# A change to a kernel

A Trainium2 kernel in raw Bass. Each change is traced through the code before it is run; then its result is given, and at the end why.

## The inputs

From the reference program:

~~~python
kernel_name = 'mk_dlrm_tower_d1_rec_r8_e3bb91'
~~~

The reference program's inputs, by name, type and shape:

~~~text
r_bottom_output: float32 [2048, 128]
ids: int32 [2048, 26]
tbl_0: float32 [125000, 128]
tbl_1: float32 [12500, 128]
tbl_2: float32 [12500, 128]
tbl_3: float32 [1000, 128]
tbl_4: float32 [1000, 128]
tbl_5: float32 [12500, 128]
tbl_6: float32 [1250, 128]
tbl_7: float32 [12500, 128]
tbl_8: float32 [12500, 128]
tbl_9: float32 [1000, 128]
tbl_10: float32 [1250, 128]
tbl_11: float32 [12500, 128]
tbl_12: float32 [12500, 128]
tbl_13: float32 [1000, 128]
tbl_14: float32 [1000, 128]
tbl_15: float32 [12500, 128]
tbl_16: float32 [1250, 128]
tbl_17: float32 [1000, 128]
tbl_18: float32 [1250, 128]
tbl_19: float32 [12500, 128]
tbl_20: float32 [1000, 128]
tbl_21: float32 [1000, 128]
tbl_22: float32 [1000, 128]
tbl_23: float32 [1000, 128]
tbl_24: float32 [1000, 128]
tbl_25: float32 [1000, 128]
W_top1: float32 [479, 512]
b_top1: float32 [512]
W_top2: float32 [512, 256]
b_top2: float32 [256]
W_top3: float32 [256, 1]
~~~

## The kernel

This version passes the check below.

~~~python
from contextlib import ExitStack
import concourse.bass as bass
from concourse import mybir
P = 128
D = 128
BATCH = 2048
TABLES = 26
SLOTS = TABLES + 1
BLOCK_TILES = 4
BLOCKS = BATCH // (P * BLOCK_TILES)
TILES = BLOCKS * BLOCK_TILES
BLOCK = P * BLOCK_TILES
HIDDEN1, HIDDEN2 = 512, 256
M1, M2 = HIDDEN1 // P, HIDDEN2 // P
ONEHOT = [3, 4, 9, 13, 14, 17, 20, 21]
ONEHOT_ROWS = 1000
CHUNKS = 8
ACT_CHUNK = 5
ROW_PARTS = ONEHOT_ROWS // CHUNKS
NH = len(ONEHOT)
GATHERED = [f for f in range(TABLES) if f not in ONEHOT]
NG = len(GATHERED)
SLOT_TABLES = GATHERED + ONEHOT
EXTRA = 4
EXTRA_TILES = 3
EXTRA_SAMPLES = P * EXTRA_TILES
FIRST_ONEHOT = ONEHOT + GATHERED[NG - EXTRA:]
GROUP = 4
GROUPS = -(-NG // GROUP)
SIZES = [min(GROUP, NG - GROUP * g) for g in range(GROUPS)]
BLOCK_GROUPS = BLOCK_TILES * GROUPS
LEFT = NG - EXTRA
FIRST_SIZES = [GROUP] * (GROUPS - 2) + [LEFT - GROUP * (GROUPS - 2) - 1, 1]
assert all(0 < n <= m for n, m in zip(FIRST_SIZES, SIZES))
RING = 2
QUADRANT = 32
GRAM = SLOTS - 1
TABLE_RING = 4
TABLES_AHEAD = TABLE_RING - 1
COLUMNS_FROM = [15, 19, 23, 11]
PAIR_TILES = 4
COLUMN_ROWS = [c + PAIR_TILES - 1 for c in COLUMNS_FROM]
ASIDE = 10
ASIDE_MOVES = [(7, 4, 10), (3, 4, 6), (1, 2, 2)]
FREE_ROW = QUADRANT * 3 + COLUMN_ROWS[3]
assert FREE_ROW + sum(n for _, _, n in ASIDE_MOVES) == P
K1 = PAIR_TILES + 1
F32 = mybir.dt.float32
F32R = mybir.dt.float32r
I32 = mybir.dt.int32
ALU = mybir.AluOpType
ACT = mybir.ActivationFunctionType
def dlrm_tower(nc, xT, ids, onehot_ids, row_numbers, gathered, onehot_tables, w1, b1, w2, b2, w3, out):
    with ExitStack() as ctx:
        def sb(name, shape, dt=F32):
            return ctx.enter_context(nc.sbuf_tensor(name, shape, dt))
        def psum(name, shape):
            return ctx.enter_context(nc.psum_tensor(name, shape, F32))
        def sem(name):
            return ctx.enter_context(nc.semaphore(name))
        identity = sb("identity", [P, P])
        index = [sb(f"index{h}", [P, 2 * NG], I32) for h in range(2)]
        rows = sb("rows", [P, RING, NG, D])
        features = sb("features", [P, BLOCK_TILES, P, SLOTS])
        bottom = sb("bottom", [P, BLOCK])
        bottom_hi = sb("bottom_hi", [P, BLOCK], F32R)
        bottom_lo = sb("bottom_lo", [P, BLOCK], F32R)
        row_number = sb("row_number", [P, CHUNKS + 2])
        distance = sb("distance", [P, BLOCK])
        table_raw = sb("table_raw", [P, 2, CHUNKS, D])
        table_hi = sb("table_hi", [P, TABLE_RING, CHUNKS, D], F32R)
        table_lo = sb("table_lo", [P, TABLE_RING, CHUNKS, D], F32R)
        wanted = sb("wanted", [P, 2, BLOCK], I32)
        pairs = sb("pairs", [P, 2, PAIR_TILES, P])
        aside = sb("aside", [P, 2, ASIDE, P])
        pairs_hi = sb("pairs_hi", [P, PAIR_TILES, BLOCK], F32R)
        pairs_lo = sb("pairs_lo", [P, PAIR_TILES, BLOCK], F32R)
        w1_hi = sb("w1_hi", [P, K1, HIDDEN1], F32R)
        w1_lo = sb("w1_lo", [P, K1, HIDDEN1], F32R)
        w2_hi = sb("w2_hi", [P, M1, HIDDEN2], F32R)
        w2_lo = sb("w2_lo", [P, M1, HIDDEN2], F32R)
        b1_sb = sb("b1_sb", [P, M1])
        b2_sb = sb("b2_sb", [P, M2])
        w3_sb = sb("w3_sb", [P, M2])
        h1 = sb("h1", [P, 2, BLOCK])
        y_sb = sb("y_sb", [1, BLOCK])
        onehot = sb("onehot", [P, CHUNKS, BLOCK], F32R)
        h1_hi = onehot[:, 0:M1]
        h1_lo = onehot[:, M1:2 * M1]
        h2 = aside[:, 1].rearrange("p c n -> p (c n)")[:, 0:M2 * BLOCK].rearrange("p (m n) -> p m n", m=M2)
        w1_raw = aside[:].rearrange("p r c n -> p (r c n)").rearrange("p (k n) -> p k n", k=K1)
        w2_raw = h1[:].rearrange("p r n -> p (r n)").rearrange("p (k n) -> p k n", k=M1)
        turned = psum("turned", [P, 2, GROUP, P])
        gram = psum("gram", [P, 2, P // 4, QUADRANT])
        acc = psum("acc", [P, 2, BLOCK])
        index_landed = [sem(f"index_landed{h}") for h in range(2)]
        rows_landed = [[sem(f"rows_landed{r}_{g}") for g in range(GROUPS)] for r in range(RING)]
        bottom_landed = sem("bottom_landed")
        raw_landed = [sem(f"raw_landed{r}") for r in range(2)]
        wanted_landed = [sem(f"wanted_landed{r}") for r in range(2)]
        w1_landed = sem("w1_landed")
        w2_landed = sem("w2_landed")
        small_landed = sem("small_landed")
        row_number_landed = sem("row_number_landed")
        aside_landed = [sem(f"aside_landed{r}") for r in range(2)]
        out_landed = sem("out_landed")
        identity_zero = sem("identity_zero")
        identity_ready = sem("identity_ready")
        transposed = sem("transposed")
        grammed = sem("grammed")
        onehot_used = sem("onehot_used")
        accumulated = sem("accumulated")
        turned_out = sem("turned_out")
        act_regrouped = sem("act_regrouped")
        acc_out = sem("acc_out")
        table_high = sem("table_high")
        distance_ready = sem("distance_ready")
        act_chunk_ready = sem("act_chunk_ready")
        weights_high = sem("weights_high")
        dve_regrouped = sem("dve_regrouped")
        table_split = sem("table_split")
        onehot_ready = sem("onehot_ready")
        weights_split = sem("weights_split")
        cleared = sem("cleared")
        slot0_ready = sem("slot0_ready")
        bottom_high = sem("bottom_high")
        bottom_split = sem("bottom_split")
        pairs_high = sem("pairs_high")
        pairs_split = sem("pairs_split")
        h1_high = sem("h1_high")
        h1_split = sem("h1_split")
        gate = {name: sem(f"gate_{name}") for name in ("sp", "pool", "act")}
        PRIME_TRANSPOSED = RING * GROUPS
        PRIME_TURNED = 2
        PRIME_GRAMMED = BLOCK_TILES
        PRIME_REGROUPED = 2
        PRIME_PAIRS = 2
        PRIME_H1 = 2
        PRIME_OUT = 16
        MLP_FILLS = M1 + M2 + 1
        ACT_QUADRANTS = (2, 3, 3, 3)
        def fills_before(b):
            return b * (NH + MLP_FILLS) + NH + EXTRA
        def fills_before_round(r):
            return 0 if isinstance(r, int) and r == 0 else fills_before(r - 1)
        def tables_of(r):
            return NH + EXTRA if isinstance(r, int) and r == 0 else NH
        def tables_before(r):
            return 0 if isinstance(r, int) and r == 0 else r * NH + EXTRA
        def landed(r, i):
            half = i % 2
            before = 0 if isinstance(r, int) and r == 0 else r * ((NH + 1 - half) // 2) + (EXTRA + 1 - half) // 2
            return 16 * (before + i // 2 + 1)
        def samples_of(r, i):
            return slice(0, BLOCK if i < NH else EXTRA_SAMPLES)
        def group_of(b, q, g):
            first = isinstance(b, int) and b == 0 and q < EXTRA_TILES
            sizes = FIRST_SIZES if first else SIZES
            return sum(sizes[:g]), sizes[g]
        def rows_count(b, q, g):
            if isinstance(b, int) and b == 0 and q < EXTRA_TILES:
                return 16 * FIRST_SIZES[g] * (q // 2 + 1)
            short = len(range(q % 2, EXTRA_TILES, 2))
            return 16 * (SIZES[g] * (2 * b + q // 2 + 1) - short * (SIZES[g] - FIRST_SIZES[g]))
        def at_least(eng, semaphore, count):
            if not (isinstance(count, int) and count <= 0):
                eng.wait_ge(semaphore, count)
        def gated(eng, name, semaphore, count):
            at_least(eng, semaphore, count)
            if not isinstance(count, int):
                eng.sem_inc(gate[name], 1)
        block = ctx.enter_context(nc.Block())
        @block.sync
        def _(sp):
            def load_raw(r, i):
                at_least(sp, table_split, tables_before(r) + (i - 1 if i >= 2 else 0))
                sp.dma_start(table_raw[0:ROW_PARTS, i % 2], onehot_tables[i].rearrange("(p c) d -> p c d", c=CHUNKS)
                             ).then_inc(raw_landed[i % 2], 16)
            def load_wanted(r, i):
                used = tables_before(r) + (i - 1 if i >= 2 else 0)
                gated(sp, "sp", onehot_ready, used * (CHUNKS - 1))
                gated(sp, "sp", act_chunk_ready, used)
                sp.dma_start(wanted[:, i % 2, :], onehot_ids[i:i + 1, bass.ds(r * BLOCK, BLOCK)].to_broadcast([P, BLOCK])
                             ).then_inc(wanted_landed[i % 2], 16)
            def load_bottom(b):
                gated(sp, "sp", bottom_split, b)
                sp.dma_start(bottom[:], xT[:, bass.ds(b * BLOCK, BLOCK)]).then_inc(bottom_landed, 16)
            def load_index(b, h):
                gated(sp, "sp", transposed, (b - 1) * BLOCK_GROUPS + (2 * h + 2) * GROUPS + PRIME_TRANSPOSED)
                sp.dma_start(index[h][:], ids[bass.ds(b, 1), h].rearrange("o p i -> (o p) i")).then_inc(
                    index_landed[h], 16)
            def move_aside(b, q):
                sp.wait_ge(act_regrouped, b * BLOCK_TILES + q + 1 + PRIME_REGROUPED)
                sp.wait_ge(dve_regrouped, b * BLOCK_TILES + q + 1 + PRIME_REGROUPED)
                row = FREE_ROW
                for c, columns, n in ASIDE_MOVES:
                    sp.dma_start(pairs[row:row + n, q % 2, 0:columns, :],
                                 aside[0:n, q % 2, c - 1:c - 1 + columns, :]).then_inc(aside_landed[q % 2], 16)
                    row += n
            sp.dma_start(index[0][:], ids[0, 0]).then_inc(index_landed[0], 16)
            load_wanted(0, 0)
            sp.dma_start(row_number[:], row_numbers).then_inc(row_number_landed, 16)
            load_raw(0, 1)
            load_wanted(0, 1)
            sp.dma_start(index[1][:], ids[0, 1]).then_inc(index_landed[1], 16)
            load_raw(0, 2)
            load_wanted(0, 2)
            load_raw(0, 3)
            for i in range(3, NH + EXTRA):
                load_wanted(0, i)
                if i == 3:
                    load_raw(0, 4)
                if i + 2 < NH + EXTRA:
                    load_raw(0, i + 2)
                if i == NH - 1:
                    load_bottom(0)
                if i == NH:
                    sp.dma_start(w1_raw, w1).then_inc(w1_landed, 16)
                if i == NH + 1:
                    sp.dma_start(w2_raw, w2).then_inc(w2_landed, 16)
                    for to, of in ((b1_sb, b1), (b2_sb, b2), (w3_sb, w3)):
                        sp.dma_start(to[:], of).then_inc(small_landed, 16)
            with sp.Fori(0, BLOCKS - 1) as b:
                for i in range(2):
                    load_raw(b + 1, i)
                    load_wanted(b + 1, i)
                load_index(b + 1, 0)
                load_bottom(b + 1)
                move_aside(b, 0)
                move_aside(b, 1)
                load_raw(b + 1, 2)
                move_aside(b, 2)
                load_raw(b + 1, 3)
                load_wanted(b + 1, 2)
                move_aside(b, 3)
                load_raw(b + 1, 4)
                load_index(b + 1, 1)
                for i in range(3, NH):
                    load_wanted(b + 1, i)
                    if i + 2 < NH:
                        load_raw(b + 1, i + 2)
            for q in range(BLOCK_TILES):
                move_aside(BLOCKS - 1, q)
            sp.wait_ge(out_landed, 16 * BLOCKS + PRIME_OUT)
        @block.gpsimd
        def _(pool):
            pool.memset(identity[:], 0.0).then_inc(identity_zero, 1)
            pool.wait_ge(identity_zero, 1)
            pool.affine_select(out=identity[:], in_=identity[:], compare_op=ALU.not_equal, fill=1.0,
                               base=0, pattern=[[-1, P]], channel_multiplier=1).then_inc(identity_ready, 1)
            def look_up_tile(b, q):
                if q % 2 == 0:
                    pool.wait_ge(index_landed[q // 2], b * 16 + 16)
                for g in range(GROUPS):
                    if g == 0:
                        gated(pool, "pool", transposed, b * BLOCK_GROUPS + q * GROUPS + 2)
                    if g == 2:
                        gated(pool, "pool", transposed, b * BLOCK_GROUPS + (q + 1) * GROUPS)
                    first, n = group_of(b, q, g)
                    for f in range(first, first + n):
                        at = (q % 2) * NG + f
                        pool.indirect_dma_start(
                            out=rows[:, q % RING, f, :], out_offset=None, in_=gathered[f],
                            in_offset=bass.IndirectOffsetOnAxis(ap=index[q // 2][:, at:at + 1], axis=0),
                        ).then_inc(rows_landed[q % RING][g], 16)
            for q in range(BLOCK_TILES):
                look_up_tile(0, q)
            with pool.Fori(1, BLOCKS) as b:
                for q in range(BLOCK_TILES):
                    look_up_tile(b, q)
        TURN_SAMPLES = 16
        TURN_TABLE = NH - GROUPS - 1
        TURN_STEPS = (1, 3)
        FIRST_TURNS = {2 + n: (n // GROUPS, n % GROUPS) for n in range(2 * GROUPS)}
        TURNS = {TURN_TABLE + g: (BLOCK_TILES, g) for g in range(GROUPS)}
        @block.tensor
        def _(pe):
            pe.sem_inc(transposed, PRIME_TRANSPOSED)
            pe.sem_inc(grammed, PRIME_GRAMMED)
            def transpose_group(b, q, g):
                n = q * GROUPS + g
                pe.wait_ge(rows_landed[q % RING][g], rows_count(b, q, g))
                pe.wait_ge(turned_out, b * BLOCK_GROUPS + n - 1 + PRIME_TURNED)
                first, size = group_of(b, q, g)
                for i in range(size):
                    last = pe.transpose(turned[:, n % 2, i, :], rows[:, q % RING, first + i, :], identity[:])
                last.then_inc(transposed, 1)
            def onehot_lookups(r):
                for i in range(tables_of(r)):
                    base = fills_before_round(r)
                    at_least(pe, acc_out, base if i == 0 else base + i - 1)
                    at_least(pe, table_split, tables_before(r) + i + 1)
                    samples = samples_of(r, i)
                    for c in range(CHUNKS):
                        if c != ACT_CHUNK:
                            pe.wait_ge(onehot_ready, (tables_before(r) + i) * (CHUNKS - 1) + c
                                       + (1 if c < ACT_CHUNK else 0))
                        else:
                            pe.wait_ge(act_chunk_ready, tables_before(r) + i + 1)
                        to, of = acc[:, i % 2, samples], onehot[0:ROW_PARTS, c, samples]
                        pe.matmul(to, table_hi[0:ROW_PARTS, i % TABLE_RING, c, :], of, start=(c == 0), stop=False)
                        last = pe.matmul(to, table_lo[0:ROW_PARTS, i % TABLE_RING, c, :], of,
                                         start=False, stop=(c == CHUNKS - 1))
                        if c < CHUNKS - 1:
                            last.then_inc(onehot_used, 1)
                        if c == CHUNKS // 2:
                            if isinstance(r, int):
                                if i in FIRST_TURNS:
                                    transpose_group(0, *FIRST_TURNS[i])
                            elif i in TURNS:
                                transpose_group(r - 1, *TURNS[i])
                    last.then_inc(accumulated, 1)
            def gram_tile(b, q, turn=None):
                pe.wait_ge(turned_out, b * BLOCK_GROUPS + (q + 1) * GROUPS + PRIME_TURNED)
                pe.wait_ge(act_regrouped, b * BLOCK_TILES + q - 1 + PRIME_REGROUPED)
                pe.wait_ge(dve_regrouped, b * BLOCK_TILES + q - 1 + PRIME_REGROUPED)
                for i in range(P):
                    at = QUADRANT * (i % 4)
                    last = pe.matmul(gram[at:at + GRAM, q % 2, i // 4, 0:GRAM],
                                     features[:, q, i, 0:GRAM], features[:, q, i, 1:SLOTS], start=True, stop=True)
                    if turn and (i + 1) % TURN_SAMPLES == 0 and (i + 1) // TURN_SAMPLES <= GROUPS:
                        turn((i + 1) // TURN_SAMPLES - 1)
                last.then_inc(grammed, 1)
            def product(to, w_hi, w_lo, x_hi, x_lo, first, last):
                pe.matmul(to, w_hi, x_hi, start=first, stop=False)
                pe.matmul(to, w_hi, x_lo, start=False, stop=False)
                return pe.matmul(to, w_lo, x_hi, start=False, stop=last)
            def mlp(b, fill, base, turn=None):
                pe.wait_ge(bottom_split, b + 1)
                for m in range(M1):
                    pe.wait_ge(acc_out, base + max(fill - 1, 0))
                    to = acc[:, fill % 2, :]
                    at = slice(m * P, (m + 1) * P)
                    for step, k in enumerate((PAIR_TILES, *range(PAIR_TILES))):
                        if k == 0 and m == 0:
                            pe.wait_ge(pairs_split, b * BLOCK_TILES + BLOCK_TILES + PRIME_PAIRS)
                        x_hi, x_lo = ((bottom_hi[:, :], bottom_lo[:, :]) if k == PAIR_TILES
                                      else (pairs_hi[:, k, :], pairs_lo[:, k, :]))
                        last = product(to, w1_hi[:, k, at], w1_lo[:, k, at], x_hi, x_lo,
                                       k == PAIR_TILES, k == PAIR_TILES - 1)
                        if turn and step in TURN_STEPS and m * len(TURN_STEPS) + TURN_STEPS.index(step) < GROUPS:
                            turn(m * len(TURN_STEPS) + TURN_STEPS.index(step))
                    last.then_inc(accumulated, 1)
                    fill += 1
                pe.wait_ge(acc_out, base + fill)
                at = [slice(m * P, (m + 1) * P) for m in range(M2)]
                for k, m in [(k, m) for ks in (range(M1 - 1), (M1 - 1,)) for m in range(M2) for k in ks]:
                    if m == 0:
                        pe.wait_ge(h1_split, b * M1 + k + 1 + PRIME_H1)
                    last = product(acc[:, (fill + m) % 2, :], w2_hi[:, k, at[m]], w2_lo[:, k, at[m]],
                                   h1_hi[:, k, :], h1_lo[:, k, :], k == 0, k == M1 - 1)
                    if k == M1 - 1:
                        last.then_inc(accumulated, 1)
                fill += M2
            def output_layer(fill, base):
                pe.wait_ge(acc_out, base + fill)
                for k in range(M2):
                    last = pe.matmul(acc[0:1, fill % 2, :], w3_sb[:, k:k + 1], h2[:, k, :],
                                     start=(k == 0), stop=(k == M2 - 1))
                last.then_inc(accumulated, 1)
            def first_gram(b, after_group1=None):
                def between(g):
                    transpose_group(b, 2, g)
                    if g == 1 and after_group1:
                        after_group1()
                pe.wait_ge(slot0_ready, b + 1)
                gram_tile(b, 0, between)
            def block_steps(b, more):
                gram_tile(b, 1, lambda g: transpose_group(b, 3, g))
                gram_tile(b, 2)
                gram_tile(b, 3)
                if more:
                    onehot_lookups(b + 1)
                    mlp(b, NH, fills_before(b), lambda g: transpose_group(b, BLOCK_TILES + 1, g))
                    first_gram(b + 1, lambda: output_layer(NH + MLP_FILLS - 1, fills_before(b)))
                else:
                    mlp(b, 0, fills_before(b))
                    output_layer(MLP_FILLS - 1, fills_before(b))
            pe.wait_ge(identity_ready, 1)
            onehot_lookups(0)
            pe.wait_ge(acc_out, NH + EXTRA)
            first_gram(0)
            pe.wait_ge(cleared, 1)
            pe.wait_ge(weights_split, 2)
            with pe.Fori(0, BLOCKS - 1) as b:
                block_steps(b, True)
            block_steps(BLOCKS - 1, False)
        def regroup(copy, q, quadrants):
            for s in quadrants:
                def of(n, c, columns):
                    return gram[QUADRANT * s:QUADRANT * s + n, q % 2, :, c - 1:c - 1 + columns].rearrange(
                        "f t k -> f k t")
                def to(t, start, n, columns):
                    return t[start:start + n, q % 2, 0:columns, :].rearrange("f k (t s) -> f s k t", s=4)[:, s]
                copy(to(aside, 0, ASIDE, ASIDE), of(ASIDE, 1, ASIDE))
                for j in range(4):
                    last = copy(to(pairs, QUADRANT * j, COLUMN_ROWS[j], PAIR_TILES),
                                of(COLUMN_ROWS[j], COLUMNS_FROM[j], PAIR_TILES))
            return last
        @block.scalar
        def _(act):
            act.sem_inc(turned_out, PRIME_TURNED)
            act.sem_inc(act_regrouped, PRIME_REGROUPED)
            act.sem_inc(out_landed, PRIME_OUT)
            def turned_group(b, q, g):
                if g == 0:
                    act.wait_ge(grammed, b * BLOCK_TILES + q + 1 - BLOCK_TILES + PRIME_GRAMMED)
                n = q * GROUPS + g
                act.wait_ge(transposed, b * BLOCK_GROUPS + n + 1 + PRIME_TRANSPOSED)
                first, size = group_of(b, q, g)
                nc.scalar.copy(
                    features[:, q % BLOCK_TILES, :, 1 + first:1 + first + size].rearrange("d b f -> d f b"),
                    turned[:, n % 2, 0:size, :]).then_inc(turned_out, 1)
            def turned_tile(b, q):
                for g in range(GROUPS):
                    turned_group(b, q, g)
            def regroup_tile(b, q):
                act.wait_ge(grammed, b * BLOCK_TILES + q + 1 + PRIME_GRAMMED)
                act.wait_ge(pairs_split, b * BLOCK_TILES + q - 1 + PRIME_PAIRS)
                regroup(nc.scalar.copy, q, range(ACT_QUADRANTS[q])).then_inc(act_regrouped, 1)
            def table_high_part(r, i):
                act.wait_ge(raw_landed[i % 2], landed(r, i))
                if i >= TABLE_RING:
                    act.wait_ge(accumulated, fills_before_round(r) + i + 1 - TABLE_RING)
                nc.scalar.copy(table_hi[0:ROW_PARTS, i % TABLE_RING], table_raw[0:ROW_PARTS, i % 2]).then_inc(
                    table_high, 1)
            def act_chunk(r, i):
                act.wait_ge(wanted_landed[i % 2], landed(r, i))
                samples = samples_of(r, i)
                at_least(act, act_chunk_ready, tables_before(r) + i)
                nc.scalar.activation(distance[0:ROW_PARTS, samples], wanted[0:ROW_PARTS, i % 2, samples], ACT.Abs,
                                     bias=row_number[0:ROW_PARTS, CHUNKS:CHUNKS + 1]).then_inc(distance_ready, 1)
                act.wait_ge(distance_ready, tables_before(r) + i + 1)
                if i >= 1:
                    act.wait_ge(onehot_used, (tables_before(r) + i - 1) * (CHUNKS - 1) + ACT_CHUNK + 1)
                nc.scalar.activation(onehot[0:ROW_PARTS, ACT_CHUNK, samples], distance[0:ROW_PARTS, samples], ACT.Relu,
                                     scale=-1.0, bias=row_number[0:ROW_PARTS, CHUNKS + 1:CHUNKS + 2]).then_inc(
                                         act_chunk_ready, 1)
            def onehot_out(r):
                for i in range(tables_of(r)):
                    if isinstance(r, int):
                        if i in FIRST_TURNS:
                            turned_group(0, *FIRST_TURNS[i])
                    elif i in TURNS:
                        turned_group(r - 1, *TURNS[i])
                    if i + 1 < tables_of(r):
                        act_chunk(r, i + 1)
                    act.wait_ge(accumulated, fills_before_round(r) + i + 1)
                    slot = 1 + (NG + i if i < NH else NG - EXTRA + i - NH)
                    samples = samples_of(r, i)
                    nc.scalar.copy(features[:, 0:samples.stop // P, :, slot].rearrange("d q b -> d (q b)"),
                                   acc[:, i % 2, samples]).then_inc(acc_out, 1)
                    if i + TABLES_AHEAD < tables_of(r):
                        table_high_part(r, i + TABLES_AHEAD)
            def mlp_out(b, fill, base, turned_of=None):
                for m in range(M1):
                    if turned_of:
                        for g in range(m * len(TURN_STEPS), min((m + 1) * len(TURN_STEPS), GROUPS)):
                            turned_of(g)
                    act.wait_ge(accumulated, base + fill + 1)
                    act.wait_ge(h1_split, b * M1 + m - 1 + PRIME_H1)
                    nc.scalar.activation(h1[:, m % 2, :], acc[:, fill % 2, :], ACT.Relu,
                                         bias=b1_sb[:, m:m + 1]).then_inc(acc_out, 1)
                    fill += 1
                for m in range(M2):
                    act.wait_ge(accumulated, base + fill + 1)
                    nc.scalar.activation(h2[:, m, :], acc[:, fill % 2, :], ACT.Relu,
                                         bias=b2_sb[:, m:m + 1]).then_inc(acc_out, 1)
                    fill += 1
            def output(b, fill, base):
                act.wait_ge(accumulated, base + fill + 1)
                act.wait_ge(out_landed, 16 * b + PRIME_OUT)
                nc.scalar.copy(y_sb[:], acc[0:1, fill % 2, :]).then_inc(acc_out, 1)
                gated(act, "act", acc_out, base + fill + 1)
                act.dma_start(out[:, bass.ds(b * BLOCK, BLOCK)], y_sb[:]).then_inc(out_landed, 16)
            def block_steps(b, more):
                for q in range(BLOCK_TILES):
                    regroup_tile(b, q)
                    if q == 0:
                        turned_tile(b, 3)
                    if more:
                        if q == 1:
                            act_chunk(b + 1, 0)
                        if q < TABLES_AHEAD:
                            table_high_part(b + 1, q)
                if more:
                    onehot_out(b + 1)
                    mlp_out(b, NH, fills_before(b), lambda g: turned_group(b, BLOCK_TILES + 1, g))
                    for g in range(GROUPS):
                        turned_group(b + 1, 2, g)
                        if g == 1:
                            output(b, NH + MLP_FILLS - 1, fills_before(b))
                else:
                    mlp_out(b, 0, fills_before(b))
                    output(b, MLP_FILLS - 1, fills_before(b))
            act.dma_start(table_raw[0:ROW_PARTS, 0], onehot_tables[0].rearrange("(p c) d -> p c d", c=CHUNKS)
                          ).then_inc(raw_landed[0], 16)
            table_high_part(0, 0)
            act.wait_ge(row_number_landed, 16)
            act_chunk(0, 0)
            for i in range(1, TABLES_AHEAD):
                table_high_part(0, i)
            onehot_out(0)
            act.wait_ge(w1_landed, 16)
            nc.scalar.copy(w1_hi[:], w1_raw).then_inc(weights_high, 1)
            act.wait_ge(w2_landed, 16)
            nc.scalar.copy(w2_hi[:], w2_raw).then_inc(weights_high, 1)
            turned_tile(0, 2)
            act.wait_ge(small_landed, 3 * 16)
            act.wait_ge(cleared, 1)
            act.wait_ge(weights_split, 2)
            with act.Fori(0, BLOCKS - 1) as b:
                block_steps(b, True)
            block_steps(BLOCKS - 1, False)
        @block.vector
        def _(dve):
            dve.sem_inc(dve_regrouped, PRIME_REGROUPED)
            dve.sem_inc(pairs_split, PRIME_PAIRS)
            dve.sem_inc(h1_split, PRIME_H1)
            def table_low_part(r, i):
                dve.wait_ge(table_high, tables_before(r) + i + 1)
                dve.tensor_tensor(table_lo[0:ROW_PARTS, i % TABLE_RING], table_raw[0:ROW_PARTS, i % 2],
                                  table_hi[0:ROW_PARTS, i % TABLE_RING], ALU.subtract).then_inc(table_split, 1)
            def onehot_chunk(r, i, c):
                if c == ACT_CHUNK:
                    return
                if c == 0:
                    dve.wait_ge(wanted_landed[i % 2], landed(r, i))
                if i >= 1:
                    if c < CHUNKS - 1:
                        dve.wait_ge(onehot_used, (tables_before(r) + i - 1) * (CHUNKS - 1) + c + 1)
                    else:
                        dve.wait_ge(accumulated, fills_before_round(r) + i)
                samples = samples_of(r, i)
                dve.tensor_scalar(onehot[0:ROW_PARTS, c, samples], wanted[0:ROW_PARTS, i % 2, samples],
                                  row_number[0:ROW_PARTS, c:c + 1], None, ALU.is_equal).then_inc(onehot_ready, 1)
            def onehots(r, i):
                for c in range(CHUNKS):
                    onehot_chunk(r, i, c)
                if TABLES_AHEAD <= i + 2 < tables_of(r):
                    table_low_part(r, i + 2)
            def fill_slot0(b):
                dve.wait_ge(bottom_landed, 16 * (b + 1))
                dve.tensor_copy(features[:, :, :, 0].rearrange("d q b -> d (q b)"), bottom[:]).then_inc(slot0_ready, 1)
            def split_bottom(b):
                dve.tensor_copy(bottom_hi[:], bottom[:]).then_inc(bottom_high, 1)
                dve.wait_ge(bottom_high, b + 1)
                dve.tensor_tensor(bottom_lo[:], bottom[:], bottom_hi[:], ALU.subtract).then_inc(bottom_split, 1)
            def regroup_tile(b, q):
                dve.wait_ge(grammed, b * BLOCK_TILES + q + 1 + PRIME_GRAMMED)
                dve.wait_ge(pairs_split, b * BLOCK_TILES + q - 1 + PRIME_PAIRS)
                regroup(dve.tensor_copy, q, range(ACT_QUADRANTS[q], 4)).then_inc(dve_regrouped, 1)
            def split_tile(b, q):
                dve.wait_ge(act_regrouped, b * BLOCK_TILES + q + 1 + PRIME_REGROUPED)
                dve.wait_ge(dve_regrouped, b * BLOCK_TILES + q + 1 + PRIME_REGROUPED)
                dve.wait_ge(aside_landed[q % 2], 16 * len(ASIDE_MOVES) * (2 * b + q // 2 + 1))
                at = slice(q * P, (q + 1) * P)
                dve.tensor_copy(pairs_hi[:, :, at], pairs[:, q % 2]).then_inc(pairs_high, 1)
                dve.wait_ge(pairs_high, b * BLOCK_TILES + q + 1)
                dve.tensor_tensor(pairs_lo[:, :, at], pairs[:, q % 2], pairs_hi[:, :, at],
                                  ALU.subtract).then_inc(pairs_split, 1)
            def split_h1(b, base):
                for m in range(M1):
                    dve.wait_ge(acc_out, base + m + 1)
                    dve.tensor_copy(h1_hi[:, m, :], h1[:, m % 2, :]).then_inc(h1_high, 1)
                    dve.wait_ge(h1_high, b * M1 + m + 1)
                    dve.tensor_tensor(h1_lo[:, m, :], h1[:, m % 2, :], h1_hi[:, m, :],
                                      ALU.subtract).then_inc(h1_split, 1)
            def block_steps(b, more):
                for q in range(BLOCK_TILES):
                    regroup_tile(b, q)
                    if more:
                        for c in range(3 * q, min(3 * q + 3, CHUNKS)):
                            onehot_chunk(b + 1, 0, c)
                    if 0 < q < 3:
                        split_tile(b, q - 1)
                    if more and q in LOW_PARTS:
                        for i in LOW_PARTS[q]:
                            table_low_part(b + 1, i)
                if more:
                    for c in range(CHUNKS):
                        onehot_chunk(b + 1, 1, c)
                    for i in range(2, TABLES_AHEAD + 1):
                        table_low_part(b + 1, i)
                    for i in range(2, NH):
                        onehots(b + 1, i)
                        if i in SPLIT_AFTER:
                            split_tile(b, SPLIT_AFTER[i])
                    split_h1(b, fills_before(b) + NH)
                    fill_slot0(b + 1)
                    split_bottom(b + 1)
                else:
                    split_tile(b, 2)
                    split_tile(b, 3)
                    split_h1(b, fills_before(b))
            LOW_PARTS = {1: (0,), 2: (1,)}
            SPLIT_AFTER = {2: 2, 4: 3}
            dve.memset(pairs[:], 0.0).then_inc(cleared, 1)
            dve.wait_ge(row_number_landed, 16)
            onehots(0, 0)
            for i in range(TABLES_AHEAD):
                table_low_part(0, i)
                if i == 1:
                    for c in range(CHUNKS):
                        onehot_chunk(0, 1, c)
            table_low_part(0, TABLES_AHEAD)
            for i in range(2, NH + EXTRA):
                onehots(0, i)
            fill_slot0(0)
            split_bottom(0)
            dve.wait_ge(weights_high, 2)
            dve.tensor_tensor(w1_lo[:], w1_raw, w1_hi[:], ALU.subtract).then_inc(weights_split, 1)
            dve.tensor_tensor(w2_lo[:], w2_raw, w2_hi[:], ALU.subtract).then_inc(weights_split, 1)
            dve.wait_ge(weights_split, 2)
            dve.wait_ge(cleared, 1)
            with dve.Fori(0, BLOCKS - 1) as b:
                block_steps(b, True)
            block_steps(BLOCKS - 1, False)
def layer1_rows():
    import numpy as np
    feature = [0] + [1 + t for t in SLOT_TABLES]
    number = {}
    for f in range(SLOTS):
        for g in range(f + 1, SLOTS):
            number[f, g] = number[g, f] = len(number) // 2
    at = np.full((P, PAIR_TILES), -1)
    for k in range(PAIR_TILES):
        for j in range(4):
            g = COLUMNS_FROM[j] + k
            for f in range(g):
                at[QUADRANT * j + f, k] = number[feature[f], feature[g]]
        row = FREE_ROW
        for c, columns, n in ASIDE_MOVES:
            if k < columns:
                for f in range(c + k):
                    at[row + f, k] = number[feature[f], feature[c + k]]
            row += n
    return at, len(number) // 2
def kernel(**inputs):
    import numpy as np
    import concourse.bacc as bacc
    from concourse.bass_utils import run_bass_kernel_spmd
    a = {name: np.asarray(v) for name, v in inputs.items()}
    at, pairs = layer1_rows()
    w1 = np.zeros((P, K1, HIDDEN1), np.float32)
    w1[:, :PAIR_TILES][at >= 0] = a["W_top1"][at[at >= 0]]
    w1[:, PAIR_TILES] = a["W_top1"][pairs:]
    row_numbers = np.arange(P * CHUNKS, dtype=np.float32).reshape(P, CHUNKS)
    row_numbers = np.concatenate([row_numbers, -row_numbers[:, ACT_CHUNK:ACT_CHUNK + 1], np.ones((P, 1), np.float32)], axis=1)
    arrays = {
        "in_xT": a["r_bottom_output"].T,
        "in_ids": a["ids"][:, GATHERED].reshape(BLOCKS, 2, 2, P, NG).transpose(0, 1, 3, 2, 4).reshape(BLOCKS, 2, P, 2 * NG),
        "in_onehot_ids": a["ids"][:, FIRST_ONEHOT].T,
        "in_row_numbers": row_numbers,
        "in_w1": w1,
        "in_b1": a["b_top1"].reshape(M1, P).T,
        "in_w2": a["W_top2"].reshape(M1, P, HIDDEN2).transpose(1, 0, 2),
        "in_b2": a["b_top2"].reshape(M2, P).T,
        "in_w3": a["W_top3"].reshape(M2, P).T,
    }
    for f in range(TABLES):
        arrays[f"in_tbl_{f}"] = a[f"tbl_{f}"]
    arrays = {name: np.ascontiguousarray(x) for name, x in arrays.items()}
    nc = bacc.Bacc("TRN2", target_bir_lowering=False, num_devices=1)
    ap = {name: nc.dram_tensor(name, x.shape, mybir.dt.from_np(x.dtype), kind="ExternalInput").ap()
          for name, x in arrays.items()}
    out = nc.dram_tensor("out", (BATCH, 1), F32, kind="ExternalOutput").ap()
    dlrm_tower(nc, ap["in_xT"], ap["in_ids"], ap["in_onehot_ids"], ap["in_row_numbers"],
               [ap[f"in_tbl_{f}"] for f in GATHERED], [ap[f"in_tbl_{f}"] for f in FIRST_ONEHOT],
               ap["in_w1"], ap["in_b1"], ap["in_w2"], ap["in_b2"], ap["in_w3"],
               out.rearrange("n o -> o n"))
    r = run_bass_kernel_spmd(nc, [arrays], core_ids=[0])
    return r.results[0]["out"]
~~~

## The check

Each version is built for the chip and then run in the instruction-level simulator with its race detector on. The run must end, and the outputs must be finite and agree with the reference within bounds. A version can fail by a data race, a semaphore race, a deadlock, NaN or inf, wrong values, a read of memory that it has not written, or a refusal by the build. The simulator fills memory that was never written with NaN and refuses most reads of bytes that still belong to an earlier tile. The race detector takes semaphore waits and drains, with what follows from them, as order. Queue order serves between TensorE's matmuls and transposes, except in the row-tile case below; on another engine it does not order a compute instruction's write after an earlier compute instruction's read, whatever the distance. It also counts as data races, when nothing orders them, two engines on one PSUM bank and 32-partition quadrant, reads included; two matmuls from different row tiles of one tiling mode into one bank and quadrant; and two Pool instructions in which different Q7 cores both read or both write the same 16 partitions, the cores being counted from each operand's start partition. A wait on an engine's compute instruction covers its earlier compute instructions. Most reads of SBUF or PSUM bytes last written under another tensor's name are refused, padding included.

## Change 1, to the kernel above

~~~diff
--- before.py
+++ after.py
@@ -270,8 +270,8 @@
                     look_up_tile(b, q)
         TURN_SAMPLES = 16
         TURN_TABLE = NH - GROUPS - 1
-        TURN_STEPS = (1, 3)
-        FIRST_TURNS = {2 + n: (n // GROUPS, n % GROUPS) for n in range(2 * GROUPS)}
+        TURN_STEPS = [(0, 1), (0, 3), (1, 1)]
+        FIRST_TURNS = {NH + EXTRA - 2 * GROUPS + n: (n // GROUPS, n % GROUPS) for n in range(2 * GROUPS)}
         TURNS = {TURN_TABLE + g: (BLOCK_TILES, g) for g in range(GROUPS)}
         @block.tensor
         def _(pe):
@@ -338,13 +338,16 @@
                                       else (pairs_hi[:, k, :], pairs_lo[:, k, :]))
                         last = product(to, w1_hi[:, k, at], w1_lo[:, k, at], x_hi, x_lo,
                                        k == PAIR_TILES, k == PAIR_TILES - 1)
-                        if turn and step in TURN_STEPS and m * len(TURN_STEPS) + TURN_STEPS.index(step) < GROUPS:
-                            turn(m * len(TURN_STEPS) + TURN_STEPS.index(step))
+                        if turn and (m, step) in TURN_STEPS:
+                            turn(TURN_STEPS.index((m, step)))
                     last.then_inc(accumulated, 1)
                     fill += 1
                 pe.wait_ge(acc_out, base + fill)
                 at = [slice(m * P, (m + 1) * P) for m in range(M2)]
                 for k, m in [(k, m) for ks in (range(M1 - 1), (M1 - 1,)) for m in range(M2) for k in ks]:
+                    if turn and (k, m) == (M1 - 1, 0):
+                        for g in range(len(TURN_STEPS), GROUPS):
+                            turn(g)
                     if m == 0:
                         pe.wait_ge(h1_split, b * M1 + k + 1 + PRIME_H1)
                     last = product(acc[:, (fill + m) % 2, :], w2_hi[:, k, at[m]], w2_lo[:, k, at[m]],
@@ -436,7 +439,7 @@
                 nc.scalar.activation(onehot[0:ROW_PARTS, ACT_CHUNK, samples], distance[0:ROW_PARTS, samples], ACT.Relu,
                                      scale=-1.0, bias=row_number[0:ROW_PARTS, CHUNKS + 1:CHUNKS + 2]).then_inc(
                                          act_chunk_ready, 1)
-            def onehot_out(r):
+            def onehot_out(r, after_first=None):
                 for i in range(tables_of(r)):
                     if isinstance(r, int):
                         if i in FIRST_TURNS:
@@ -450,18 +453,24 @@
                     samples = samples_of(r, i)
                     nc.scalar.copy(features[:, 0:samples.stop // P, :, slot].rearrange("d q b -> d (q b)"),
                                    acc[:, i % 2, samples]).then_inc(acc_out, 1)
+                    if i == 0 and after_first:
+                        after_first()
                     if i + TABLES_AHEAD < tables_of(r):
                         table_high_part(r, i + TABLES_AHEAD)
             def mlp_out(b, fill, base, turned_of=None):
                 for m in range(M1):
                     if turned_of:
-                        for g in range(m * len(TURN_STEPS), min((m + 1) * len(TURN_STEPS), GROUPS)):
-                            turned_of(g)
+                        for g, (at, _) in enumerate(TURN_STEPS):
+                            if at == m:
+                                turned_of(g)
                     act.wait_ge(accumulated, base + fill + 1)
                     act.wait_ge(h1_split, b * M1 + m - 1 + PRIME_H1)
                     nc.scalar.activation(h1[:, m % 2, :], acc[:, fill % 2, :], ACT.Relu,
                                          bias=b1_sb[:, m:m + 1]).then_inc(acc_out, 1)
                     fill += 1
+                if turned_of:
+                    for g in range(len(TURN_STEPS), GROUPS):
+                        turned_of(g)
                 for m in range(M2):
                     act.wait_ge(accumulated, base + fill + 1)
                     nc.scalar.activation(h2[:, m, :], acc[:, fill % 2, :], ACT.Relu,
@@ -474,7 +483,7 @@
                 gated(act, "act", acc_out, base + fill + 1)
                 act.dma_start(out[:, bass.ds(b * BLOCK, BLOCK)], y_sb[:]).then_inc(out_landed, 16)
             def block_steps(b, more):
-                for q in range(BLOCK_TILES):
+                for q in range(BLOCK_TILES - 1):
                     regroup_tile(b, q)
                     if q == 0:
                         turned_tile(b, 3)
@@ -484,13 +493,14 @@
                         if q < TABLES_AHEAD:
                             table_high_part(b + 1, q)
                 if more:
-                    onehot_out(b + 1)
+                    onehot_out(b + 1, lambda: regroup_tile(b, 3))
                     mlp_out(b, NH, fills_before(b), lambda g: turned_group(b, BLOCK_TILES + 1, g))
                     for g in range(GROUPS):
                         turned_group(b + 1, 2, g)
                         if g == 1:
                             output(b, NH + MLP_FILLS - 1, fills_before(b))
                 else:
+                    regroup_tile(b, 3)
                     mlp_out(b, 0, fills_before(b))
                     output(b, MLP_FILLS - 1, fills_before(b))
             act.dma_start(table_raw[0:ROW_PARTS, 0], onehot_tables[0].rearrange("(p c) d -> p c d", c=CHUNKS)
@@ -567,22 +577,28 @@
                     dve.tensor_tensor(h1_lo[:, m, :], h1[:, m % 2, :], h1_hi[:, m, :],
                                       ALU.subtract).then_inc(h1_split, 1)
             def block_steps(b, more):
-                for q in range(BLOCK_TILES):
+                for q in range(BLOCK_TILES - 1):
                     regroup_tile(b, q)
                     if more:
                         for c in range(3 * q, min(3 * q + 3, CHUNKS)):
                             onehot_chunk(b + 1, 0, c)
-                    if 0 < q < 3:
+                    if q:
                         split_tile(b, q - 1)
                     if more and q in LOW_PARTS:
                         for i in LOW_PARTS[q]:
                             table_low_part(b + 1, i)
                 if more:
-                    for c in range(CHUNKS):
-                        onehot_chunk(b + 1, 1, c)
-                    for i in range(2, TABLES_AHEAD + 1):
+                    for i in (1, 2):
+                        for c in range(CHUNKS):
+                            onehot_chunk(b + 1, i, c)
+                        if i == 1:
+                            table_low_part(b + 1, 2)
+                    regroup_tile(b, 3)
+                    for i in range(3, 5):
                         table_low_part(b + 1, i)
-                    for i in range(2, NH):
+                        if i == 3:
+                            split_tile(b, 2)
+                    for i in range(3, NH):
                         onehots(b + 1, i)
                         if i in SPLIT_AFTER:
                             split_tile(b, SPLIT_AFTER[i])
@@ -590,11 +606,12 @@
                     fill_slot0(b + 1)
                     split_bottom(b + 1)
                 else:
+                    regroup_tile(b, 3)
                     split_tile(b, 2)
                     split_tile(b, 3)
                     split_h1(b, fills_before(b))
             LOW_PARTS = {1: (0,), 2: (1,)}
-            SPLIT_AFTER = {2: 2, 4: 3}
+            SPLIT_AFTER = {5: 3}
             dve.memset(pairs[:], 0.0).then_inc(cleared, 1)
             dve.wait_ge(row_number_landed, 16)
             onehots(0, 0)
~~~

### Trace

1. The hunks in order.
   - `TURN_STEPS` becomes (m, step) pairs. `FIRST_TURNS` starts at NH + EXTRA - 2*GROUPS = 8+4-10 = 2, the same 2..11 as before.
   - PE `mlp` turns g0, g1 in m=0 and g2 in m=1. It turns g3, g4 before product (k,m)=(3,0). This touches the `turned` banks, `transposed` and `turned_out`.
   - ACT `onehot_out` gains `after_first`. `mlp_out` copies g0, g1 before m=0, g2 before m=1, and g3, g4 after the four h1 activations.
   - ACT `block_steps` moves `regroup_tile(b,3)` behind the first acc copy of round b+1. In the last block it follows the q loop. This touches `gram` slot 1, `aside`/`pairs` slot 1 and `act_regrouped`.
   - DVE `block_steps` runs q=0..2, one-hots of tables 1 and 2 with low part 2, regroup 3, low 3, split 2, low 4, then `onehots` from 3. `SPLIT_AFTER` is {5: 3}. The last block gets regroup 3 before splits 2 and 3.

2. Are the transposes of tile 5 still paired with their copies? Constants: GROUPS=5, M1=4, M2=2, n=25+g. With the prime of 2 removed, `pe.wait_ge(turned_out, b * BLOCK_GROUPS + n - 1 + PRIME_TURNED)` asks for n-1 copies. g0 asks 24, g1 asks 25 (tile 4 complete), and g2 asks 26 (g0 copied). g3 asks 27 (g1 copied) and g4 asks 28 (g2 copied). ACT copies g2 before h1 m=1, so neither g3 nor g4 needs a copy that lies behind it. Slots: g3 is n=28, slot 0, last used by n=26, which is g1. g4 is slot 1, last used by g2. Each bank has been read before it is rewritten.

3. Can layer 2 deadlock? The product order is (0,0),(1,0),(2,0),(0,1),(1,1),(2,1),(3,0),(3,1), so the new condition is met once. PE first waits for `acc_out` base+12, which includes h1 m=3. ACT reaches that activation before `turned_of(3)`; its `h1_split` wait there asks only for splits 0 and 1. PE then does six products, whose `h1_split` need of 3 is fed by DVE from `acc_out`. It transposes g3, g4 and then waits for split 4. DVE makes split 4 from h1 m=3, already written. ACT's copies wait on transposes issued before that wait. The chain advances. With `turn` None in the last block, both turn places are skipped, and ACT gets `turned_of=None` there too.

4. Do the transposes disturb the open accumulation groups in `acc`? `turned` is 2 x 512 fp32, two banks; `gram` is 2 x 1024 fp32, four banks; `acc` is two. The Trainium skill's PSUM page bounds clearing by the written bank and quadrants, so `acc` keeps its bits.

5. Pool and SP gates count `transposed`. The transpose order stays tile 2, 3, 4, 5 and the counts are unchanged. Rows for tile 5, groups 2 onward, ask (b+1)*20+10-10 = b*20+20 real transposes, all done by tile 3. Rows for tile 5 therefore do not wait on tile 5's own transposes. `load_index(b+1, 1)` asks for b*20+20 real, also early.

6. ACT before the moved regroup: q=0..2 does regroups 0..2, `act_chunk(b+1,0)` at q=1 and high parts 0, 1, 2. Then `act_chunk(b+1,1)` waits for `onehot_used` tb*7+6, so PE must be in table 0. Does PE need regroup 3? `gram_tile(b,3)` asks for b*4+2 real regroups, tiles 0 and 1. Table 0 needs chunks 0..7 (DVE chunks 0-2, 3-4, 6-7 at q=0, 1, 2) and low 0 (q=1). Nothing there needs regroup 3.

7. The acc copy for table 0 writes `features`, which gram tile 3 reads, and now runs before ACT waits for grammed tile 3. Is that a race? The copy follows `act.wait_ge(accumulated, fills_before_round(r) + i + 1)`. That matmul comes after gram 3 on PE, and the TensorE page of the skill says matmuls start and complete in program order. The wait covers the reads.

8. ACT regroup 3 then waits for grammed tile 3 and `pairs_split` real b*4+2. DVE supplies split 1 at q=2, after `aside_landed[1]` for tile 1. So the DMA reads of `aside` slot 1 and the readers of `pairs` slot 1 are finished. `h2` shares `aside` slot 1: its readers in `output_layer(b-1)` precede gram tile 0's increment. The next `h2` write follows split 3 through `pairs_split`, PE and `accumulated`.

9. DVE, middle trip. One-hots of table 1 need PE through table 0, available. Low 2 needs high 2, whose raw load comes after move_aside 1 and `table_split` tb+1, from low 0. One-hots of table 2 need `wanted` 2. SP issues it after move_aside 2 and `load_raw(b+1, 3)` (`table_split` tb+2), but before `move_aside(b, 3)`. Thus SP is not stuck on regroup 3 at that point. Its `act_chunk_ready` tb+1 and `onehot_ready` (tb+1)*7 are met.

10. Chunk 7 of table 2 waits for PE to finish table 1. Table 1 needs `acc_out` base, low 1, DVE chunks and ACT chunk 1, all issued before ACT's regroup 3. DVE then reaches its regroup 3, needing split 1, present. ACT regroup 3 does not wait on DVE regroup 3, so no cycle closes there.

11. Low 3 needs high 3: ACT issues it right after its regroup, and raw 3 was already issued. Split 2 needs aside moves of tile 2, already issued. Low 4 needs high 4, raw 4. SP loads raw 4 after both regroups 3 and `table_split` tb+3, given by low 2. ACT reaches high 4 after the table 1 copy and `act_chunk(b+1,2)`, needing `wanted` 2 and PE table 1. All hold. PE table 2 needs low 2, chunks 2 and `acc_out` base+1, and its transpose of group 20 wants 19 copies, present.

12. Are low parts and one-hots each issued once? Low: 0, 1, 2, 3, 4, then `onehots(3)` gives 5, 4 gives 6, 5 gives 7; i+2=8 stops. One-hots: 0, 1, 2, 3..7. Order stays ascending, so each count still names its table. `load_raw` 5 waits tb+4, freeing slot 1 after low 3. Ring slot 0 for table 4 waits for `accumulated` +1.

13. Splits: 0, 1, 2, then 3 after table 5, four in order, before PE's b*4+4 real wait. Regroup 0 of the next block asks for (b+1)*4-1, through split 2, so `pairs` slot 0 is free; regroup 1 asks for split 3.

14. Bank conflicts on late regroup 3: ACT takes quadrants 0..2 and DVE quadrant 3 of slot 1. PE's next gram tile uses slot 0, asking for real b*4+3. The tile after asks for b*4+4, which includes regroup 3. Between them PE writes only `acc` and `turned`. The access is ordered.

15. Last block: ACT and DVE both run regroup 3 after q=2, with split 1 done at DVE q=2; splits 2 and 3 follow the moves SP makes. No wait lacks its increment.

16. No fault was met. The riskiest new access is the late regroup of `gram` and `aside` slot 1, with the `features` write now ahead of it. The `accumulated` wait closes the latter. The regroup is closed by the `pairs_split` wait before it and by `pe.wait_ge(act_regrouped, b * BLOCK_TILES + q - 1 + PRIME_REGROUPED)` with its DVE twin before the next slot 1 write. The version is expected to pass.

Verdict before the run: it passes the check (chance of passing: 92 in 100).

### Result

The version passed the check.

## Why change 1 passed

A near version deadlocked:

~~~text
DeadlockException: Deadlock detected!
simulate(): machine quiescent with 45 timeline(s) still parked — deadlock:
  core 0 I-1160: parked on SemWait { wait: SyncWait { sync_type: semaphore, id: 130, ant_name: Some("turned_out"), wait_mode: sem_ge_imm, wait_value: Some(12), wait_reg: None }, receive_overhead_ns: 29 }
  core 0 I-163: parked on SemWait { wait: SyncWait { sync_type: semaphore, id: 131, ant_name: Some("act_regrouped"), wait_mode: sem_ge_reg, wait_value: None, wait_reg: Some("SP_tmp_160") }, receive_overhead_ns: 0 }
[cut]
~~~

From that version to this one (the hunks that bear on the fault; 12 others are left out):

~~~diff
--- before.py
+++ after.py
@@ -22,5 +22,5 @@
 NG = len(GATHERED)
 SLOT_TABLES = GATHERED + ONEHOT
-EXTRA = 3
+EXTRA = 4
 EXTRA_TILES = 3
 EXTRA_SAMPLES = P * EXTRA_TILES
@@ -271,6 +271,6 @@
         TURN_SAMPLES = 16
         TURN_TABLE = NH - GROUPS - 1
-        TURN_STEPS = (1, 3)
-        FIRST_TURNS = {2 + n: (n // GROUPS, n % GROUPS) for n in range(2 * GROUPS)}
+        TURN_STEPS = [(0, 1), (0, 3), (1, 1)]
+        FIRST_TURNS = {NH + EXTRA - 2 * GROUPS + n: (n // GROUPS, n % GROUPS) for n in range(2 * GROUPS)}
         TURNS = {TURN_TABLE + g: (BLOCK_TILES, g) for g in range(GROUPS)}
         @block.tensor
~~~

The place that breaks most easily is the start-up round. `onehot_lookups(0)` makes a turn only for an i that its loop reaches. Here `tables_of(0)` = 8 + 4 = 12, so i runs 0 to 11. `FIRST_TURNS` starts at 8 + 4 - 10 = 2 and covers 2 to 11, so all ten groups of tiles 0 and 1 are transposed and copied.

The near version had `EXTRA = 3` with `2 + n`: i ended at 10, and key 11 (tile 1, group 4) was dropped on PE and ACT alike. ACT had made nine copies, so `turned_out` stood at 2 + 9 = 11. In `first_gram(0)` PE's group n = 10 asks 11 and passes, giving ten transposes. Group n = 11 asks 12, the value in the message. ACT's first copy in `turned_tile(0, 2)` asks `transposed` for eleven real ones and has ten. Neither moves. SP's parked `act_regrouped` wait is likely a follower in `move_aside`.

The deciding rule comes from the code: PE's `turned_out` waits from group n = 11 on, and ACT's `transposed` waits from n = 10 on, count all ten first turns. The kernel before the change kept `2 + n`, but its `EXTRA = 4` protected it. The new expression also follows `EXTRA`; with 3 it would give 1 to 10 (not run). The reordered regroups and late turns close by their own counts.

On a chip. No chip run of this version is shown, and a pass in the simulator leaves that open.

The trace in hindsight. The forecast was right. Steps 2, 3 and 6 to 14 decided it: their recounted waits show that the split turns and late regroup 3 close no cycle. Step 1 found keys 2 to 11 but never set them against the twelve tables of round 0, the bound that the near version broke; being unchanged from the passing kernel, it did no harm. The pass settles the doubts about deadlock and race in the simulator for steps 7, 8 and 14. The order of the `features` write in step 7 rests on TensorE's program-order completion, which the Trainium skill's TensorE page states.

To carry over. When work is hung on chosen trips of a loop through a table of keys, check that every key lies inside the loop's range for the current constants, since a dropped key leaves later semaphore counts short.
